# A change to a kernel

A Trainium2 kernel in Tile. Each change is traced through the code before it is run; then its result is given, and at the end why.

## The inputs

From the reference program:

~~~python
kernel_name = 'mk_seq_preln_d4_jaxref_r8_04e8bd'
~~~

The reference program's inputs, by name, type and shape:

~~~text
L0_attn_x: float32 [16, 256, 128]
L0_attn_Wq: float32 [128, 1024]
L0_attn_Wk: float32 [128, 1024]
L0_attn_Wv: float32 [128, 1024]
L0_attn_Wo: float32 [1024, 128]
L0_attn_W_feat: float32 [64, 128]
L0_ffn_W1: float32 [512, 128]
L0_ffn_W2: float32 [128, 512]
L0_ffn_ln_g: float32 [128]
L0_ffn_ln_b: float32 [128]
L0_ffn_router_W: float32 [64, 128]
L0_ffn_router_b: float32 [64]
L0_ffn_raw_U: float32 [64, 128]
L0_ffn_raw_V: float32 [64, 128]
L0_ffn_gamma: float32 [1, 1, 128]
L1_attn_w_q: float32 [128, 1024]
L1_attn_w_kv: float32 [128, 2048]
L1_attn_w_out: float32 [1024, 128]
L1_attn_b_out: float32 [128]
L1_attn_scale: float32 [1, 16, 1, 1]
L1_ffn_kernel: float32 [128, 128]
L1_ffn_bias: float32 [128]
L1_ffn_a: float32 [128, 16]
L1_ffn_b: float32 [16, 128]
L2_attn_Win: float32 [128, 512]
L2_attn_bin: float32 [512]
L2_attn_Wx: float32 [256, 40]
L2_attn_bx: float32 [40]
L2_attn_Wdt: float32 [8, 256]
L2_attn_bdt: float32 [256]
L2_attn_A_log: float32 [256, 16]
L2_attn_Dp: float32 [256]
L2_attn_Wout: float32 [256, 128]
L2_attn_bout: float32 [128]
L2_ffn_Wg: float32 [128, 8]
L2_ffn_bg: float32 [8]
L2_ffn_W1: float32 [8, 128, 512]
L2_ffn_b1: float32 [8, 512]
L2_ffn_W2: float32 [8, 512, 128]
L2_ffn_b2: float32 [8, 128]
L2_ffn_gamma: float32 [128]
L2_ffn_beta: float32 [128]
L3_attn_Wq: float32 [128, 128]
L3_attn_Wk: float32 [128, 128]
L3_attn_Wv: float32 [128, 128]
L3_attn_Wo: float32 [128, 128]
L3_attn_delta: float32 [128]
L3_attn_G1: float32 [128, 64]
L3_attn_G2: float32 [64, 128]
L3_attn_norm_w: float32 [128]
L3_ffn_Wqkv: float32 [6, 128, 3072]
L3_ffn_q_scale: float32 [6, 64]
L3_ffn_k_scale: float32 [6, 64]
L3_ffn_Wo: float32 [6, 1024, 128]
L3_ffn_ln_g: float32 [6, 128]
L3_ffn_ln_b: float32 [6, 128]
L3_ffn_W1: float32 [6, 128, 682]
L3_ffn_b1: float32 [6, 682]
L3_ffn_W2: float32 [6, 341, 128]
L3_ffn_b2: float32 [6, 128]
~~~

## The kernel

This version passes the check below. Parts that the changes do not touch are left out, as marked.

~~~python
import math
from contextlib import ExitStack
import numpy as np
import concourse.bass as bass
import concourse.tile as tile
from concourse import bass_isa, mybir
from concourse.masks import make_identity
from concourse._compat import with_exitstack
F32 = mybir.dt.float32
AF = mybir.ActivationFunctionType
ALU = mybir.AluOpType
AX = mybir.AxisListType
PSUM = bass.MemoryType.PSUM
P = 128
NB, S, D = 16, 256, 128
GT = 512
NG = NB * S // GT
NT = GT // P
NBG = GT // S
H, HD = 16, 64
INNER = H * HD
NF = 128
FF0, NE0 = 512, 64
DIN, NST, RANK = 256, 16, 8
EXP_N, DFF = 8, 512
GD = 64
DEPTH, WIN, DI = 6, 32, 341
HALVES = (1, 2, 4, 8, 16, 32, 64, 128)
NLEV = len(HALVES)
NEG = -1.0e30
STAGES = 8
class Ops:
    def __init__(self, ctx, tc, a):
        self.tc, self.nc, self.a = tc, tc.nc, a
        nc = self.nc
        pool = lambda name, bufs, **kw: ctx.enter_context(tc.tile_pool(name=name, bufs=bufs, **kw))
        self.const = pool("const", 1)
        self.wrot = pool("wrot", 2)
        self.work = pool("work", 2)
        self.small = pool("small", 4)
        self.ps4 = pool("ps4", 4, space=PSUM)
        self.ps2 = pool("ps2", 2, space=PSUM)
        self.X = []
        xv = a["L0_attn_x"].rearrange("b s d -> (b s) d")
        for g in range(NG):
            t = self.const.tile([P, NT, D], F32, tag=f"x{g}", name=f"x{g}")
            nc.sync.dma_start(out=t, in_=xv[g * GT : (g + 1) * GT, :].rearrange("(t p) d -> p t d", p=P))
            self.X.append(t)
        self.ident = self.ctile([P, P], "ident")
        make_identity(nc, self.ident)
        self.ones = self.ctile([P, S], "ones")
        nc.gpsimd.memset(self.ones, 1.0)
        self.nhalf = self.ctile([P, 64], "nhalf")
        nc.gpsimd.memset(self.nhalf, -0.5)
    def ctile(self, shape, name):
        return self.const.tile(shape, F32, tag=name, name=name)
    def mm4(self, shape=(P, GT)):
        return self.ps4.tile(list(shape), F32, tag="a", name="psa")
    def mmb(self, shape=(P, GT)):
        return self.ps2.tile(list(shape), F32, tag="b", name="psb")
    def mmc(self, shape=(P, GT)):
        return self.ps2.tile(list(shape), F32, tag="c", name="psc")
    def load(self, pool, shape, name, src, bufs=1):
        t = pool.tile(shape, F32, tag=name, name=name, bufs=bufs)
        self.nc.sync.dma_start(out=t, in_=src)
        return t
    def row_bias(self, pool, name):
        v = self.a[name]
        return self.load(pool, [1, v.shape[-1]], name, v.rearrange("(o n) -> o n", o=1))
    def col(self, pool, name, src, bufs=1):
        return self.load(pool, [src.shape[0], 1], name, src.rearrange("(p o) -> p o", o=1), bufs)
    def bcast_row(self, pool, name, src, parts=P, bufs=1):
        return self.load(pool, [parts, src.shape[0]], name, src.partition_broadcast(parts), bufs)
    def power(self, out, base):
        n = base.free_size() if hasattr(base, "free_size") else base.shape[-1]
        self.nc.gpsimd.tensor_tensor(out, base, self.nhalf[: base.shape[0], :n], ALU.pow)
    def ln_stats(self, src):
        nc = self.nc
        st = self.small.tile([P, NT, 6], F32, tag="st", name="st")
        mv = self.small.tile([P, NT, 2], F32, tag="mv", name="mv")
        for t in range(NT):
            nc.vector.bn_stats(st[:, t, :], src[:, t, :])
            nc.vector.bn_aggr(mv[:, t, :], st[:, t, :])
        return mv, self.rstd(mv)
    def rstd(self, mv, eps=1e-5):
        ve = self.small.tile([P, NT], F32, tag="ve", name="ve")
        rs = self.small.tile([P, NT], F32, tag="rs", name="rs")
        self.nc.vector.tensor_scalar(ve, mv[:, :, 1], eps, None, ALU.add)
        self.power(rs, ve)
        return rs
    def layernorm(self, src, out=None):
        mv, rs = self.ln_stats(src)
        xf = self.work.tile([P, NT, D], F32, tag="xf", name="xf") if out is None else out
        for t in range(NT):
            self.nc.vector.tensor_scalar(
                xf[:, t, :], src[:, t, :], mv[:, t, 0:1], rs[:, t : t + 1], ALU.subtract, ALU.mult
            )
        return xf, mv, rs
    def transposed(self, xf):
        ps = self.mm4((P, NT, P))
        for t in range(NT):
            self.nc.tensor.transpose(ps[:, t, :], xf[:, t, :], self.ident)
        return ps
    def ln_T(self, g):
        xf, mv, rs = self.layernorm(self.X[g])
        ps = self.transposed(xf)
        xT = self.work.tile([P, GT], F32, tag="xT", name="xT")
        self.nc.scalar.copy(xT, ps.rearrange("p t d -> p (t d)"))
        return xT, mv, rs
    def add_to(self, x, ps):
        self.nc.vector.tensor_tensor(x, x, ps, ALU.add)
    def values(self, xT, wv):
        nc = self.nc
        out = []
        for t in range(NT):
            va = self.work.tile([P, H, HD + 1], F32, tag="va", name="va", bufs=5)
            nc.gpsimd.memset(va[:, :, HD : HD + 1], 1.0)
            for hf in range(2):
                ps = self.mm4()
                nc.tensor.matmul(
                    out=ps, lhsT=xT[:, t * P : (t + 1) * P], rhs=wv[:, hf * 512 : (hf + 1) * 512], start=True, stop=True
                )
                nc.scalar.copy(va[:, hf * 8 : hf * 8 + 8, 0:HD], ps.rearrange("p (h d) -> p h d", d=HD))
            out.append(va)
        return out
    def log1p(self, out, e, tmp_pool, tag):
        nc = self.nc
        l = tmp_pool.tile(list(e.shape), F32, tag=tag + "l", name=tag + "l")
        nc.scalar.activation(l, e, AF.Ln, bias=1.0)
        w = tmp_pool.tile(list(e.shape), F32, tag=tag + "w", name=tag + "w")
        nc.gpsimd.tensor_scalar(w, e, 1.0, -1.0, ALU.add, ALU.add)
        nc.gpsimd.tensor_tensor(w, e, w, ALU.subtract)
        nc.gpsimd.tensor_tensor(out, l, w, ALU.add)
    def attn_weights(self, q, k, v, wo):
        w3 = self.wrot.tile([P, 3, INNER], F32, tag="w3", name="w3")
        for i, src in enumerate((q, k, v)):
            self.nc.sync.dma_start(out=w3[:, i, :], in_=src)
        wot = self.load(self.wrot, [P, H // 2, D], "wo", wo.rearrange("(c p) d -> p c d", p=P), 2)
        return w3, wot
def l0_attn(o, wp):
    nc, a, tc = o.nc, o.a, o.tc
    w3, wo = o.attn_weights(a["L0_attn_Wq"], a["L0_attn_Wk"], a["L0_attn_Wv"], a["L0_attn_Wo"])
    with ExitStack() as ctx:
        wk = ctx.enter_context(tc.tile_pool(name="l0a", bufs=2))
        wfa = wk.tile([P, 2, NF], F32, tag="wfa", name="wfa", bufs=1)
        nc.gpsimd.memset(wfa, -0.5)
        nc.sync.dma_start(out=wfa[0:64, 0, :], in_=a["L0_attn_W_feat"])
        nc.sync.dma_start(out=wfa[64:128, 1, :], in_=a["L0_attn_W_feat"])
        cm = wk.tile([P, 3, P], F32, tag="cm", name="cm", bufs=1)
        nc.gpsimd.memset(cm, 1.0 / NF)
        for b in (0, 2):
            nc.gpsimd.affine_select(
                out=cm[:, b, :], in_=cm[:, b, :], pattern=[[1, P]], compare_op=ALU.is_ge,
                fill=0.0, base=0, channel_multiplier=-1,
            )
        for g in range(NG):
            xT, _, _ = o.ln_T(g)
            va = o.values(xT, w3[:, 2, :])
            yT = wk.tile([P, H // 2, GT], F32, tag="yT", name="yT", bufs=1)
            for hp in range(H // 2):
                feat = {}
                for i in range(2):
                    ps = o.mm4()
                    nc.tensor.matmul(out=ps, lhsT=w3[:, i, hp * P : (hp + 1) * P], rhs=xT, start=True, stop=True)
                    for j in range(2):
                        lo, hi = slice(64 * j, 64 * j + 64), slice(64 - 64 * j, 128 - 64 * j)
                        rh = wk.tile([P, GT], F32, tag="rh", name="rh", bufs=4)
                        nc.vector.tensor_copy(rh[lo, :], ps[lo, :])
                        nc.scalar.activation(rh[hi, :], ps[lo, :], AF.Square)
                        pf = o.mm4()
                        nc.tensor.matmul(out=pf, lhsT=wfa[:, j, :], rhs=rh, start=True, stop=True)
                        f = wk.tile([P, GT], F32, tag=f"f{i}{j}", name=f"f{i}{j}")
# ... lines 173 to 175 left out
                for b in range(NBG):
                    t0 = b * S
                    po = o.mmc((P, 2, 2, HD + 1))
                    for j in range(2):
# ... lines 180 to 188 left out
                        am = wk.tile([P, 3, P], F32, tag="am", name="am", bufs=3)
                        nc.vector.tensor_tensor(am, pa, cm, ALU.mult)
                        v0, v1 = va[2 * b], va[2 * b + 1]
                        nc.tensor.matmul(out=po[:, 0, j, :], lhsT=am[:, 0, :], rhs=v0[:, h, :], start=True, stop=True)
                        nc.tensor.matmul(out=po[:, 1, j, :], lhsT=am[:, 1, :], rhs=v0[:, h, :], start=True, stop=False)
                        nc.tensor.matmul(out=po[:, 1, j, :], lhsT=am[:, 2, :], rhs=v1[:, h, :], start=False, stop=True)
                    den = o.small.tile([P, 2, 2, 1], F32, tag="den", name="den")
                    nc.vector.tensor_scalar(den, po[:, :, :, HD : HD + 1], 1e-6, None, ALU.add)
                    nc.vector.reciprocal(den, den)
                    y = wk.tile([P, 2, 2, HD], F32, tag="y", name="y")
                    nc.vector.tensor_tensor(y, po[:, :, :, 0:HD], den.to_broadcast([P, 2, 2, HD]), ALU.mult)
                    for c in range(2):
                        nc.tensor.transpose(py[:, 2 * b + c, :], y[:, c, :, :].rearrange("p h d -> p (h d)"), o.ident)
                nc.scalar.copy(yT[:, hp, :], py.rearrange("p t d -> p (t d)"))
            out_proj(o, o.X[g], yT, wo)
def out_proj(o, x, yT, wo, bias=None):
    nc = o.nc
    n = wo.shape[1]
    ps = o.mm4((P, NT, P))
    for t in range(NT):
        for c in range(n):
            nc.tensor.matmul(
                out=ps[:, t, :], lhsT=yT[:, c, t * P : (t + 1) * P], rhs=wo[:, c, :],
                start=(c == 0), stop=(c == n - 1 and bias is None),
            )
        if bias is not None:
            nc.tensor.matmul(out=ps[:, t, :], lhsT=o.ones[0:1, 0:P], rhs=bias, start=False, stop=True)
    o.add_to(x, ps)
def l0_ffn(o, wp):
# ... lines 218 to 221 left out
    with ExitStack() as ctx:
        wk = ctx.enter_context(tc.tile_pool(name="l0f", bufs=2))
        one = lambda shape, name: wk.tile(shape, F32, tag=name, name=name, bufs=1)
# ... lines 225 to 229 left out
        ru = one([P, 2 * NE0], "f0ru")
        nc.vector.tensor_scalar(ru[:, 0:NE0], rw, g_c, None, ALU.mult)
        pb = o.mmb((P, NE0))
        nc.tensor.matmul(out=pb, lhsT=b_c.to_broadcast([P, P]), rhs=rw, start=True, stop=False)
# ... lines 234 to 237 left out
        for nm in ("raw_U", "raw_V"):
            u = o.load(wk, [NE0, D], "f0" + nm, a[pre + nm])
            sq = one([NE0, D], "f0sq" + nm)
            nc.scalar.activation(sq, u, AF.Square)
            n2 = one([NE0, 1], "f0n2" + nm)
            nc.vector.tensor_reduce(n2, sq, AX.X, ALU.add)
            nc.vector.tensor_scalar(n2, n2, 1e-12, None, ALU.max)
            rn = one([NE0, 1], "f0rn" + nm)
            o.power(rn, n2)
            nc.vector.tensor_scalar(u, u, rn, None, ALU.mult)
            unit.append(u)
        pu = o.mmb((P, NE0))
# ... lines 250 to 253 left out
        for g in range(NG):
            xT, mv, rs = o.ln_T(g)
            v2 = o.small.tile([P, NT], F32, tag="v2", name="v2")
            nc.vector.tensor_tensor(v2, rs, rs, ALU.mult)
            nc.vector.tensor_tensor(v2, v2, mv[:, :, 1], ALU.mult)
            nc.vector.tensor_scalar(v2, v2, 1e-5, None, ALU.add)
            rs2 = o.small.tile([P, NT], F32, tag="rs2", name="rs2")
            o.power(rs2, v2)
# ... lines 262 to 265 left out
            r = wk.tile(sh, F32, tag="r", name="r")
            for t in range(NT):
                nc.vector.scalar_tensor_tensor(
                    r[:, t, :], pr[:, t, 0:NE0], rs2[:, t : t + 1], rbb, ALU.mult, ALU.add
                )
            nc.vector.tensor_scalar(r, r, 10.0, -10.0, ALU.min, ALU.max)
            hid = wk.tile(sh, F32, tag="hid", name="hid")
            nc.vector.tensor_copy(hid, pr[:, :, NE0:])
            m8 = o.small.tile([P, NT, 8], F32, tag="m8", name="m8")
            rep = wk.tile(sh, F32, tag="rep", name="rep")
# ... lines 276 to 279 left out
            ab = wk.tile(sh, F32, tag="ab", name="ab")
            nc.scalar.activation(ab, r, AF.Abs)
            nc.scalar.activation(ab, ab, AF.Exp, scale=-1.0)
            al = wk.tile(sh, F32, tag="al", name="al")
            o.log1p(al, ab, wk, "f0")
            nc.vector.scalar_tensor_tensor(al, r, 0.0, al, ALU.max, ALU.add)
            nc.vector.tensor_tensor(al, al, rep, ALU.mult)
            ss = o.small.tile([P, NT], F32, tag="ss", name="ss")
            nc.vector.tensor_reduce(ss, al, AX.X, ALU.add)
            th = o.small.tile([P, NT], F32, tag="th", name="th")
            nc.scalar.activation(th, ss, AF.Tanh)
            nc.vector.tensor_scalar(ss, ss, 1e-6, None, ALU.add)
            nc.vector.reciprocal(ss, ss)
            nc.vector.tensor_tensor(th, th, ss, ALU.mult)
            nc.gpsimd.tensor_tensor(hid, hid, al, ALU.mult)
            nc.gpsimd.tensor_tensor(hid, hid, th.unsqueeze(2).to_broadcast(sh), ALU.mult)
            pw = o.mmb((NE0, NT, P))
            for t in range(NT):
                nc.tensor.transpose(pw[:, t, :], hid[:, t, :], o.ident)
            wT = wk.tile([NE0, NT, P], F32, tag="wT", name="wT")
            nc.scalar.copy(wT, pw)
            hT = wk.tile([P, FF0 // P, GT], F32, tag="hT", name="hT")
            for c in range(FF0 // P):
# ... lines 303 to 305 left out
            po = o.mmc((P, NT, D))
            for t in range(NT):
                nc.tensor.matmul(out=po[:, t, :], lhsT=wT[:, t, :], rhs=vg, start=True, stop=False)
                for c in range(FF0 // P):
                    nc.tensor.matmul(
                        out=po[:, t, :], lhsT=hT[:, c, t * P : (t + 1) * P], rhs=w2[:, c, :],
                        start=False, stop=(c == FF0 // P - 1),
                    )
            o.add_to(o.X[g], po)
def unit_rows(o, wk, pq, h0, nh, n2, sq):
    nc = o.nc
    nc.scalar.activation(sq[:, 0 : nh * HD], pq, AF.Square)
    nc.vector.tensor_reduce(
        n2[:, h0 : h0 + nh], sq[:, 0 : nh * HD].rearrange("p (h d) -> p h d", d=HD), AX.X, ALU.add
    )
def normed_heads(o, wk, xT, t, w, qn, factor=None):
    nc = o.nc
    n2 = o.small.tile([P, H], F32, tag="n2", name="n2")
    rn = o.small.tile([P, H], F32, tag="rn", name="rn")
    halves = []
    for hf in range(2):
        pq = o.mm4()
        nc.tensor.matmul(
            out=pq, lhsT=xT[:, t * P : (t + 1) * P], rhs=w[:, hf * 512 : (hf + 1) * 512], start=True, stop=True
        )
        sq = wk.tile([P, 512], F32, tag="sq", name="sq")
        unit_rows(o, wk, pq, hf * 8, 8, n2, sq)
        halves.append(pq)
    nc.vector.tensor_scalar(n2, n2, 1e-24, None, ALU.max)
    o.power(rn, n2)
    if factor is not None:
        nc.vector.tensor_tensor(rn, rn, factor, ALU.mult)
    for hf, pq in enumerate(halves):
        nc.vector.tensor_tensor(
            qn[:, hf * 8 : hf * 8 + 8, :], pq.rearrange("p (h d) -> p h d", d=HD),
            rn[:, hf * 8 : hf * 8 + 8].unsqueeze(2).to_broadcast([P, 8, HD]), ALU.mult,
        )
def heads_T(o, dst, qn, c, scalar=True):
    nc = o.nc
    flat = qn.rearrange("p h d -> p (h d)")
    for i in range(2):
        ps = o.mm4((P, 4, P))
        for k in range(4):
            nc.tensor.transpose(ps[:, k, :], flat[:, (4 * i + k) * P : (4 * i + k + 1) * P], o.ident)
        (nc.scalar.copy if scalar else nc.vector.tensor_copy)(dst[:, 4 * i : 4 * i + 4, c * P : (c + 1) * P], ps)
def over_denominator(o, po, y):
    nc = o.nc
    rd = o.small.tile([P, 4, 1], F32, tag="rd", name="rd")
    nc.vector.reciprocal(rd, po[:, :, HD : HD + 1])
    nc.vector.tensor_tensor(y, po[:, :, 0:HD], rd.to_broadcast([P, 4, HD]), ALU.mult)
def l1_attn(o, wp):
    nc, a, tc = o.nc, o.a, o.tc
    wkv = a["L1_attn_w_kv"]
    w3, wo = o.attn_weights(a["L1_attn_w_q"], wkv[:, 0:INNER], wkv[:, INNER:], a["L1_attn_w_out"])
    with ExitStack() as ctx:
        wk = ctx.enter_context(tc.tile_pool(name="l1a", bufs=2))
# ... lines 362 to 364 left out
        for g in range(NG):
            xT, _, _ = o.ln_T(g)
            va = o.values(xT, w3[:, 2, :])
            yT = wk.tile([P, H // 2, GT], F32, tag="yT", name="yT", bufs=1)
            for b in range(NBG):
                qk = []
                for i in range(2):
                    dst = wk.tile([P, H // 2, S], F32, tag=f"qkT{i}", name=f"qkT{i}", bufs=1 + i)
                    for c in range(2):
                        qn = wk.tile([P, H, HD], F32, tag="qn", name="qn")
                        normed_heads(o, wk, xT, 2 * b + c, w3[:, i, :], qn, sc if i == 0 else None)
                        heads_T(o, dst, qn, c)
                    qk.append(dst)
                qT, kT = qk
                for c in range(2):
                    yrow = wk.tile([P, H, HD], F32, tag="yrow", name="yrow")
                    for hq in range(H // 4):
                        po = o.mmc((P, 4, HD + 1))
                        for j in range(2):
                            r = slice(64 * j, 64 * j + 64)
                            psm = o.mmb((P, 2, S))
                            for i in range(2):
                                hp = 2 * hq + i
                                nc.tensor.matmul(
                                    out=psm[:, i, :], lhsT=qT[r, hp, c * P : (c + 1) * P], rhs=kT[r, hp, :],
                                    start=True, stop=True,
                                )
                            nm = o.small.tile([P, 2], F32, tag="nm", name="nm")
                            nc.vector.tensor_reduce(nm, psm, AX.X, ALU.max, negate=True)
                            pr = wk.tile([P, 2, S], F32, tag="pr", name="pr")
# ... lines 395 to 400 left out
                            prT = wk.tile([P, 2, 2, P], F32, tag="prT", name="prT")
                            nc.vector.tensor_copy(prT, pt)
                            for i in range(2):
                                h = 4 * hq + 2 * i + j
                                for s in range(2):
                                    nc.tensor.matmul(
                                        out=po[:, 2 * i + j, :], lhsT=prT[:, i, s, :], rhs=va[2 * b + s][:, h, :],
                                        start=(s == 0), stop=(s == 1),
                                    )
                        over_denominator(o, po, yrow[:, 4 * hq : 4 * hq + 4, :])
                    heads_T(o, yT, yrow, 2 * b + c)
            out_proj(o, o.X[g], yT, wo, bo)
def l1_ffn(o, wp):
    nc, a, tc = o.nc, o.a, o.tc
    with ExitStack() as ctx:
        wk = ctx.enter_context(tc.tile_pool(name="l1f", bufs=1))
        w = o.load(wk, [P, D], "f1w", a["L1_ffn_kernel"])
        aT = o.load(wk, [16, D], "f1a", a["loraT"])
        bb = o.load(wk, [16, D], "f1b", a["L1_ffn_b"])
        bias = o.row_bias(wk, "L1_ffn_bias")
        mx = wk.tile([P, 1], F32, tag="f1mx", name="f1mx")
        nc.vector.tensor_reduce(mx, w, AX.X, ALU.max, apply_absolute_value=True)
        am = wk.tile([P, 1], F32, tag="f1am", name="f1am")
        nc.gpsimd.partition_all_reduce(am, mx, P, bass_isa.ReduceOp.max)
        scale = wk.tile([P, 1], F32, tag="f1sc", name="f1sc")
        nc.vector.tensor_scalar(scale, am, 1.0 / 7.0, None, ALU.mult)
        inv = wk.tile([P, 1], F32, tag="f1inv", name="f1inv")
        nc.vector.reciprocal(inv, scale)
        magic = 12582912.0
        nc.vector.tensor_scalar(w, w, inv, magic, ALU.mult, ALU.add)
        nc.vector.tensor_scalar(w, w, -magic, 7.0, ALU.add, ALU.min)
        nc.vector.tensor_scalar(w, w, -8.0, scale, ALU.max, ALU.mult)
        pl = o.mmb((P, D))
        nc.tensor.matmul(out=pl, lhsT=aT, rhs=bb, start=True, stop=True)
        nc.vector.tensor_tensor(w, w, pl, ALU.add)
        for g in range(NG):
            xT, _, _ = o.ln_T(g)
            ps = o.mm4((P, NT, D))
            for t in range(NT):
                nc.tensor.matmul(out=ps[:, t, :], lhsT=xT[:, t * P : (t + 1) * P], rhs=w, start=True, stop=False)
                nc.tensor.matmul(out=ps[:, t, :], lhsT=o.ones[0:1, 0:P], rhs=bias, start=False, stop=True)
            o.add_to(o.X[g], ps)
def l2_attn(o, wp):
    nc, a, tc = o.nc, o.a, o.tc
    pre = "L2_attn_"
    NC_ = DIN // P
    NX = RANK + 2 * NST
# ... lines 448 to 451 left out
    with ExitStack() as ctx:
        wk = ctx.enter_context(tc.tile_pool(name="l2a", bufs=2))
# ... lines 454 to 459 left out
        nc.scalar.activation(na, na, AF.Exp)
        nc.vector.tensor_scalar(na, na, -1.0, None, ALU.mult)
        for g in range(NG):
            xT, _, _ = o.ln_T(g)
            xs = wk.tile([P, NC_, GT], F32, tag="xs", name="xs")
            sz = wk.tile([P, NC_, GT], F32, tag="sz", name="sz")
            for c in range(2 * NC_):
                ps = o.mmb()
                nc.tensor.matmul(out=ps, lhsT=win[:, c * P : (c + 1) * P], rhs=xT, start=True, stop=True)
                dst = xs[:, c, :] if c < NC_ else sz[:, c - NC_, :]
                nc.scalar.activation(dst, ps, AF.Silu, bias=b_in[:, c : c + 1])
            px = o.mmb((NX, GT))
            for c in range(NC_):
                nc.tensor.matmul(out=px, lhsT=wx[:, c, :], rhs=xs[:, c, :], start=(c == 0), stop=(c == NC_ - 1))
            xp = wk.tile([NX, GT], F32, tag="xp", name="xp")
            nc.vector.tensor_scalar(xp, px, b_x, None, ALU.add)
            de = wk.tile([P, NC_, GT], F32, tag="de", name="de")
            u = wk.tile([P, NC_, GT], F32, tag="u", name="u")
            for c in range(NC_):
                pd = o.mmb()
                nc.tensor.matmul(out=pd, lhsT=wdt[:, c * P : (c + 1) * P], rhs=xp[0:RANK, :], start=True, stop=True)
                ab = wk.tile([P, GT], F32, tag="ab", name="ab")
                nc.scalar.activation(ab, pd, AF.Abs, bias=b_dt[:, c : c + 1])
                nc.scalar.activation(ab, ab, AF.Exp, scale=-1.0)
                rl = wk.tile([P, GT], F32, tag="rl", name="rl")
                nc.vector.tensor_scalar(rl, pd, b_dt[:, c : c + 1], 0.0, ALU.add, ALU.max)
                o.log1p(de[:, c, :], ab, wk, "m")
                nc.gpsimd.tensor_tensor(de[:, c, :], de[:, c, :], rl, ALU.add)
                nc.gpsimd.tensor_tensor(u[:, c, :], de[:, c, :], xs[:, c, :], ALU.mult)
            py = [o.mmc() for _ in range(NC_)]
            for n in range(NST):
# ... lines 491 to 497 left out
                for c in range(NC_):
                    da = wk.tile([P, GT], F32, tag="da", name="da", bufs=3)
                    nc.scalar.activation(da, de[:, c, :], AF.Exp, scale=na[:, c, n : n + 1])
                    nc.gpsimd.memset(da.rearrange("p (b s) -> p b s", s=S)[:, :, 0:1], 0.0)
                    hb = wk.tile([P, GT], F32, tag="hb", name="hb")
                    nc.vector.tensor_tensor(hb, u[:, c, :], bc[0], ALU.mult)
                    hs = wk.tile([P, GT], F32, tag="hs", name="hs", bufs=3)
                    nc.vector.tensor_tensor_scan(hs, da, hb, 0.0, ALU.mult, ALU.add)
                    hc = wk.tile([P, GT], F32, tag="hc", name="hc", bufs=3)
                    nc.vector.tensor_tensor(hc, hs, bc[1], ALU.mult)
                    nc.tensor.matmul(out=py[c], lhsT=o.ident, rhs=hc, start=(n == 0), stop=(n == NST - 1))
            yT = wk.tile([P, NC_, GT], F32, tag="myT", name="myT")
            for c in range(NC_):
                nc.vector.scalar_tensor_tensor(yT[:, c, :], xs[:, c, :], d_p[:, c : c + 1], py[c], ALU.mult, ALU.add)
                nc.gpsimd.tensor_tensor(yT[:, c, :], yT[:, c, :], sz[:, c, :], ALU.mult)
            out_proj(o, o.X[g], yT, wout, bo)
def l2_ffn(o, wp):
    nc, a, tc = o.nc, o.a, o.tc
    pre = "L2_ffn_"
    NCH = DFF // P
    w1 = wp.tile([P, EXP_N, DFF], F32, tag="ew1", name="ew1")
    w2 = wp.tile([P, EXP_N, NCH, D], F32, tag="ew2", name="ew2")
    for e in range(EXP_N):
        nc.sync.dma_start(out=w1[:, e, :], in_=a[pre + "W1"][e])
        nc.sync.dma_start(out=w2[:, e, :, :], in_=a[pre + "W2"][e].rearrange("(c p) d -> p c d", p=P))
    with ExitStack() as ctx:
        wk = ctx.enter_context(tc.tile_pool(name="l2f", bufs=2))
# ... lines 525 to 530 left out
        for g in range(NG):
# ... lines 532 to 537 left out
            st = lambda nm: o.small.tile([P, NT], F32, tag=nm, name=nm)
            mx = st("emx")
            nc.vector.tensor_reduce(mx, pl, AX.X, ALU.max)
            w = wk.tile(sh, F32, tag="w", name="w")
            nc.vector.tensor_tensor(w, pl, mx.unsqueeze(2).to_broadcast(sh), ALU.subtract)
            nc.scalar.activation(w, w, AF.Exp)
            sm = st("esm")
            nc.vector.tensor_reduce(sm, w, AX.X, ALU.add)
            nc.vector.reciprocal(sm, sm)
            wpad = wk.tile([P, NT, 2 * EXP_N], F32, tag="wpad", name="wpad")
            nc.gpsimd.memset(wpad, -1.0)
            nc.vector.tensor_tensor(wpad[:, :, 0:EXP_N], w, sm.unsqueeze(2).to_broadcast(sh), ALU.mult)
            m8 = wk.tile([P, NT, 8], F32, tag="em8", name="em8")
            top = wk.tile([P, NT, 8], F32, tag="etop", name="etop")
            nc.gpsimd.memset(top, -1.0)
            rep = wk.tile([P, NT, 2 * EXP_N], F32, tag="erep", name="erep")
# ... lines 554 to 557 left out
            cw = wk.tile(sh, F32, tag="cw", name="cw")
# ... lines 559 to 568 left out
            cwT = wk.tile([EXP_N, NT, P], F32, tag="cwT", name="cwT")
            nc.scalar.copy(cwT, pc)
            acc = wk.tile([P, NT, D], F32, tag="acc", name="acc")
# ... lines 572 to 575 left out
            for e in range(EXP_N):
                hT = wk.tile([P, NCH, GT], F32, tag="ehT", name="ehT")
# ... lines 578 to 597 left out
def l3_attn(o, wp):
# ... lines 599 to 601 left out
    with ExitStack() as ctx:
        wk = ctx.enter_context(tc.tile_pool(name="l3a", bufs=2))
# ... lines 604 to 608 left out
        for g in range(NG):
            xT, _, _ = o.ln_T(g)
            t512 = lambda nm, bufs=2: wk.tile([P, GT], F32, tag=nm, name=nm, bufs=bufs)
# ... lines 612 to 628 left out
            v = wk.tile([P, NT, D], F32, tag="gv", name="gv")
# ... lines 630 to 635 left out
            tw = wk.tile([P, NLEV, GT], F32, tag="gtw", name="gtw", bufs=1)
# ... lines 637 to 649 left out
            hg = wk.tile([GD, GT], F32, tag="ghg", name="ghg", bufs=1)
# ... lines 651 to 654 left out
            gate = wk.tile([P, NT, D], F32, tag="ggate", name="ggate", bufs=1)
            nc.scalar.activation(gate, pg2, AF.Sigmoid)
            og = wk.tile([P, NT, D], F32, tag="gog", name="gog")
            for t in range(NT):
# ... lines 659 to 661 left out
                for j in range(2):
                    r = slice(64 * j, 64 * j + 64)
                    am = wk.tile([P, NLEV, P], F32, tag="gam", name="gam")
# ... lines 665 to 671 left out
                    A = wk.tile([P, P], F32, tag="gA", name="gA")
                    nc.vector.tensor_reduce(A, am.rearrange("p l t -> p t l"), AX.X, ALU.add)
                    if t % 2 == 1:
# ... lines 675 to 678 left out
                        A2 = wk.tile([P, P], F32, tag="gA2", name="gA2")
# ... lines 680 to 683 left out
            sq = wk.tile([P, NT, D], F32, tag="gsq", name="gsq", bufs=1)
            nc.scalar.activation(sq, og, AF.Square)
            ms = o.small.tile([P, NT, 2], F32, tag="gms", name="gms")
            nc.vector.tensor_reduce(ms, sq.rearrange("p t (h d) -> p t h d", d=GD), AX.X, ALU.add)
            nc.vector.tensor_scalar(ms, ms, 1.0 / GD, 1e-5, ALU.mult, ALU.add)
            rm = o.small.tile([P, NT * 2], F32, tag="grm", name="grm")
# ... lines 690 to 693 left out
            ogT = wk.tile([P, 1, GT], F32, tag="gogT", name="gogT", bufs=1)
            nc.vector.tensor_scalar(ogT[:, 0, :], pt.rearrange("p t d -> p (t d)"), nw, None, ALU.mult)
            out_proj(o, o.X[g], ogT, w["Wo"].unsqueeze(1))
def l3_ffn(o, out):
    nc, a, tc = o.nc, o.a, o.tc
    pre = "L3_ffn_"
    CH = [(0, P), (P, P), (2 * P, DI - 2 * P)]
    with ExitStack() as ctx:
        wk = ctx.enter_context(tc.tile_pool(name="l3f", bufs=2))
        cst = ctx.enter_context(tc.tile_pool(name="l3c", bufs=1))
        rope = o.load(cst, [P, 4, 2, HD], "rope", a["rope"].rearrange("p (i c d) -> p i c d", c=2, d=HD))
        band = o.load(cst, [P, P], "band", a["band"])
        btail = o.load(cst, [WIN, WIN], "btail", a["band_tail"])
        shift = o.load(cst, [P, 2, P], "shift", a["shift"].rearrange("p (i t) -> p i t", t=P))
        xi = []
        for g in range(NG):
            t = cst.tile([P, NT, D], F32, tag=f"xi{g}", name=f"xi{g}")
            o.layernorm(o.X[g], t)
            xi.append(t)
        for i in range(DEPTH):
            wqkv = a[pre + "Wqkv"][i]
            w3, wo = o.attn_weights(
                wqkv[:, 0:INNER], wqkv[:, INNER : 2 * INNER], wqkv[:, 2 * INNER :], a[pre + "Wo"][i]
            )
            w1 = o.load(wk, [P, 2 * DI], "hw1", a[pre + "W1"][i], 2)
            w2 = wk.tile([P, 3, D], F32, tag="hw2", name="hw2")
            for c, (c0, n) in enumerate(CH):
                nc.sync.dma_start(out=w2[0:n, c, :], in_=a[pre + "W2"][i][c0 : c0 + n, :])
            b1 = o.load(wk, [P, 6], "hb1", a["hb1T"][i], 2)
            b2 = o.load(wk, [1, D], "hb2", a[pre + "b2"][i : i + 1, :], 2)
            lg = o.col(wk, "hlg", a[pre + "ln_g"][i], 2)
            lb = o.col(wk, "hlb", a[pre + "ln_b"][i], 2)
            tab = wk.tile([P, 4, 2, HD], F32, tag="tab", name="tab")
            for n, nm in enumerate(("q_scale", "k_scale")):
                s_ = o.bcast_row(wk, "hs" + nm, a[pre + nm][i], bufs=2)
                nc.gpsimd.tensor_tensor(
                    tab[:, 2 * n, :, :], rope[:, 2 * n, :, :], s_.unsqueeze(1).to_broadcast([P, 2, HD]), ALU.mult
                )
                sw = s_.rearrange("p (two d) -> p two d", two=2)
                for x in range(2):
                    nc.gpsimd.tensor_tensor(
                        tab[:, 2 * n + 1, :, 32 * x : 32 * x + 32], rope[:, 2 * n + 1, :, 32 * x : 32 * x + 32],
                        sw[:, 1 - x, :].unsqueeze(1).to_broadcast([P, 2, 32]), ALU.mult,
                    )
            for g in range(NG):
                local_attention(o, wk, xi[g], w3, wo, tab, band, btail)
            for g in range(NG):
                gated_mlp(o, wk, xi[g], shift, w1, w2, b1, b2, lg, lb, CH)
        for g in range(NG):
            nc.vector.tensor_tensor(o.X[g], o.X[g], xi[g], ALU.add)
            nc.sync.dma_start(
                out=out[g * GT : (g + 1) * GT, :].rearrange("(t p) d -> p t d", p=P), in_=o.X[g]
            )
def local_attention(o, wk, x, w3, wo, tab, band, btail):
    nc = o.nc
    ps = o.transposed(x).rearrange("p t d -> p (t d)")
    xT = o.work.tile([P, GT], F32, tag="xT", name="xT")
    nc.scalar.copy(xT[0:64, :], ps[0:64, :])
    xv = xT.rearrange("p (b s) -> p b s", s=S)
    nc.gpsimd.memset(xv[64:128, :, 0:1], 0.0)
    nc.vector.tensor_copy(xv[64:128, :, 1:S], ps.rearrange("p (b s) -> p b s", s=S)[64:128, :, 0 : S - 1])
    va = o.values(xT, w3[:, 2, :])
    yT = wk.tile([P, H // 2, GT], F32, tag="yT", name="yT", bufs=1)
    for b in range(NBG):
        qk = []
        for i in range(2):
            dst = wk.tile([P, H // 2, S], F32, tag=f"qkT{i}", name=f"qkT{i}", bufs=1)
            for c in range(2):
                qn = wk.tile([P, H, HD], F32, tag="qn", name="qn")
                normed_heads(o, wk, xT, 2 * b + c, w3[:, i, :], qn)
                sn = wk.tile([P, H, HD], F32, tag="sn", name="sn")
                for y in range(2):
                    lo, hi = slice(32 * y, 32 * y + 32), slice(32 - 32 * y, 64 - 32 * y)
                    nc.gpsimd.tensor_tensor(
                        sn[:, :, lo], qn[:, :, hi],
                        tab[:, 2 * i + 1, c, lo].unsqueeze(1).to_broadcast([P, H, 32]), ALU.mult,
                    )
                nc.vector.tensor_tensor(
                    qn, qn, tab[:, 2 * i, c, :].unsqueeze(1).to_broadcast([P, H, HD]), ALU.mult
                )
                nc.gpsimd.tensor_tensor(qn, qn, sn, ALU.add)
                heads_T(o, dst, qn, c)
            qk.append(dst)
        qT, kT = qk
        for c in range(2):
            W = P + WIN * c
            cur = slice(c * P, (c + 1) * P)
            yrow = wk.tile([P, H, HD], F32, tag="yrow", name="yrow")
            for hq in range(H // 4):
                psm = o.mmb((P, 4, P))
                sm = wk.tile([P, 4, P + WIN], F32, tag="sm", name="sm")
                r = slice(64 * (hq % 2), 64 * (hq % 2) + 64)
                pair = lambda j: 4 * (hq // 2) + j
                for j in range(4):
                    nc.tensor.matmul(
# ... lines 789 to 793 left out
                if c == 1:
                    ptl = o.mmc((WIN, 4, WIN))
                    for j in range(4):
# ... lines 797 to 799 left out
                        )
                    nc.gpsimd.memset(sm[:, :, P:], NEG)
                    nc.vector.scalar_tensor_tensor(
                        sm[0:WIN, :, P:], ptl, 8.0, btail.unsqueeze(1).to_broadcast([WIN, 4, WIN]), ALU.mult, ALU.add
                    )
                nm = o.small.tile([P, 4], F32, tag="nm", name="nm")
# ... lines 806 to 811 left out
                prT = wk.tile([P, 4, P], F32, tag="prT", name="prT")
                nc.vector.tensor_copy(prT, pt)
                if c == 1:
# ... lines 815 to 819 left out
                    prT2 = wk.tile([P, 4, P], F32, tag="prT2", name="prT2")
                    nc.scalar.copy(prT2[P - WIN : P, :, :], pt2[P - WIN : P, :, :])
                po = o.mmb((P, 4, HD + 1))
                for j in range(4):
                    h = 2 * pair(j) + hq % 2
                    nc.tensor.matmul(
                        out=po[:, j, :], lhsT=prT[:, j, :], rhs=va[2 * b + c][:, h, :], start=True, stop=(c == 0)
                    )
                    if c == 1:
                        nc.tensor.matmul(
                            out=po[:, j, :], lhsT=prT2[P - WIN : P, j, :], rhs=va[2 * b][P - WIN : P, h, :],
                            start=False, stop=True,
                        )
                over_denominator(o, po, yrow.rearrange("p (n two) d -> p n two d", two=2)[:, 4 * (hq // 2) : 4 * (hq // 2) + 4, hq % 2, :])
            heads_T(o, yT, yrow, 2 * b + c)
    out_proj(o, x, yT, wo)
def gated_mlp(o, wk, x, shift, w1, w2, b1, b2, lg, lb, CH):
    nc = o.nc
    half = D // 2
    pss = o.mmb((P, NT, half))
    for t in range(NT):
        odd = t % 2 == 1
        nc.tensor.matmul(out=pss[:, t, :], lhsT=shift[:, 0, :], rhs=x[:, t, half:], start=True, stop=not odd)
        if odd:
            nc.tensor.matmul(out=pss[:, t, :], lhsT=shift[:, 1, :], rhs=x[:, t - 1, half:], start=False, stop=True)
    st = o.small.tile([P, NT, 2, 6], F32, tag="st2", name="st2")
    mv = o.small.tile([P, NT, 2], F32, tag="mv", name="mv")
    for t in range(NT):
        nc.vector.bn_stats(st[:, t, 0, :], x[:, t, 0:half])
        nc.vector.bn_stats(st[:, t, 1, :], pss[:, t, :])
        nc.vector.bn_aggr(mv[:, t, :], st[:, t, :, :].rearrange("p a b -> p (a b)"))
    rs = o.rstd(mv)
    xn = o.work.tile([P, NT, D], F32, tag="xf", name="xf")
    for t in range(NT):
        for src, dst in ((x[:, t, 0:half], xn[:, t, 0:half]), (pss[:, t, :], xn[:, t, half:])):
            nc.vector.tensor_scalar(dst, src, mv[:, t, 0:1], rs[:, t : t + 1], ALU.subtract, ALU.mult)
    pt = o.transposed(xn)
    xT = o.work.tile([P, GT], F32, tag="xT", name="xT")
    nc.scalar.activation(xT, pt.rearrange("p t d -> p (t d)"), AF.Identity, bias=lb, scale=lg)
    hT = wk.tile([P, 3, GT], F32, tag="hhT", name="hhT")
    for c, (c0, n) in enumerate(CH):
        pg, pa = o.mm4(), o.mm4()
        nc.tensor.matmul(out=pg[0:n, :], lhsT=w1[:, DI + c0 : DI + c0 + n], rhs=xT, start=True, stop=True)
        nc.tensor.matmul(out=pa[0:n, :], lhsT=w1[:, c0 : c0 + n], rhs=xT, start=True, stop=True)
        gl = wk.tile([P, GT], F32, tag="hgl", name="hgl")
        nc.scalar.activation(gl[0:n, :], pg[0:n, :], AF.Gelu, bias=b1[0:n, 3 + c : 4 + c])
        nc.vector.scalar_tensor_tensor(
            hT[0:n, c, :], pa[0:n, :], b1[0:n, c : c + 1], gl[0:n, :], ALU.add, ALU.mult
        )
    po = o.mmc((P, NT, D))
    for t in range(NT):
        for c, (c0, n) in enumerate(CH):
            nc.tensor.matmul(
                out=po[:, t, :], lhsT=hT[0:n, c, t * P : (t + 1) * P], rhs=w2[0:n, c, :], start=(c == 0), stop=False
            )
        nc.tensor.matmul(out=po[:, t, :], lhsT=o.ones[0:1, 0:P], rhs=b2, start=False, stop=True)
    o.add_to(x, po)
@with_exitstack
def tile_network(ctx: ExitStack, tc: tile.TileContext, a, out):
    nc = tc.nc
    o = Ops(ctx, tc, a)
    out = out.rearrange("b s d -> (b s) d")
    with tc.tile_pool(name="wfirst", bufs=1) as wp:
        for layer in (l0_attn, l0_ffn, l1_attn, l1_ffn, l2_attn, l2_ffn, l3_attn)[:STAGES]:
            layer(o, wp)
    if STAGES >= 8:
        l3_ffn(o, out)
    else:
        for g in range(NG):
            nc.sync.dma_start(
                out=out[g * GT : (g + 1) * GT, :].rearrange("(t p) d -> p t d", p=P), in_=o.X[g]
            )
def _shape_constants():
    f = np.float32
    half = np.arange(0, HD, 2, dtype=f)
    inv_freq = (f(1.0) / np.power(f(10000.0), half / f(HD))).astype(f)
    t = np.arange(S, dtype=f)
    freqs = t[:, None] * inv_freq[None, :]
    freqs = np.concatenate([freqs, freqs], -1)
    base = (half + f(0.4 * HD)) / f(1.4 * HD)
    power = (t - S // 2) / f(WIN // 2)
    scale = np.power(base[None, :], power[:, None]).astype(f)
    scale = np.concatenate([scale, scale], -1)
    sign = np.concatenate([-np.ones(HD // 2, f), np.ones(HD // 2, f)])
    cos, sin = np.cos(freqs), np.sin(freqs) * sign
    tabs = np.stack([cos * scale, sin * scale, cos / scale, sin / scale]).astype(f)
    rope = tabs.reshape(4, 2, P, HD).transpose(2, 0, 1, 3).reshape(P, -1)
    s, u = np.arange(P)[:, None], np.arange(P)[None, :]
    masks = [s == u]
    for w in HALVES[:-1]:
        masks.append((s // (2 * w) == u // (2 * w)) & (s % (2 * w) < w) & (u % (2 * w) >= w))
    q, k = np.arange(P)[:, None], np.arange(P)[None, :]
    band = np.where((k <= q) & (k >= q - WIN), 0.0, NEG)
    tail = np.where(k[:, :WIN] >= q[:WIN], 0.0, NEG)
    step = np.stack([u == s + 1, (s == P - 1) & (u == 0)], 1)
    return {
        "rope": rope, "level_masks": np.stack(masks, 1).reshape(P, -1), "band": band, "band_tail": tail,
        "shift": step.reshape(P, -1),
    }
def _laid_out(x):
    col = lambda v: v.reshape(-1, P).T
    hb1 = np.zeros((DEPTH, 2, 3 * P), np.float32)
    hb1[:, :, :DI] = x["L3_ffn_b1"].reshape(DEPTH, 2, DI)
    return {
        "w1T": x["L0_ffn_W1"].T, "w2T": x["L0_ffn_W2"].T, "rwT": x["L0_ffn_router_W"].T, "loraT": x["L1_ffn_a"].T,
        "binT": col(x["L2_attn_bin"]), "bdtT": col(x["L2_attn_bdt"]), "DpT": col(x["L2_attn_Dp"]),
        "eb1T": x["L2_ffn_b1"].reshape(EXP_N, DFF // P, P).transpose(2, 0, 1).reshape(P, -1),
        "hb1T": hb1.reshape(DEPTH, 6, P).transpose(0, 2, 1),
    }
_REPLACED = {
# ... lines 930 to 932 left out
def kernel(**inputs):
    import concourse.bacc as _bacc
    from concourse.bass_utils import run_bass_kernel_spmd as _run
    inputs = {k: np.asarray(v) for k, v in inputs.items()}
    given = {k: v for k, v in inputs.items() if k not in _REPLACED}
# ... lines 938 to 941 left out
    for name, v in given.items():
        v = np.ascontiguousarray(v)
        arrays[f"in_{name}_dram"] = v
        args[name] = nc.dram_tensor(f"in_{name}_dram", v.shape, mybir.dt.from_np(v.dtype), kind="ExternalInput").ap()
    out = nc.dram_tensor("out_0_dram", (NB, S, D), F32, kind="ExternalOutput").ap()
    with tile.TileContext(nc) as tc:
        tile_network(tc, args, out)
    r = _run(nc, [arrays], core_ids=[0])
    return r.results[0]["out_0_dram"]
~~~

## The check

Each version is built for the chip and then run in the instruction-level simulator with its race detector on. The run must end, and the outputs must be finite and agree with the reference within bounds. A version can fail by a data race, a semaphore race, a deadlock, NaN or inf, wrong values, a read of memory that it has not written, or a refusal by the build. The simulator fills memory that was never written with NaN and refuses most reads of bytes that still belong to an earlier tile. Tile gives a tile its slot at its first write; tiles of one tag take their slots in the order in which the code first writes them, while other ready work may be reordered; a deadlock over slots is found when the kernel is built.

## Change 1, to the kernel above

~~~diff
--- before.py
+++ after.py
@@ -1,4 +1,3 @@
-import math
 from contextlib import ExitStack
 import numpy as np
 import concourse.bass as bass
@@ -28,7 +27,6 @@
 HALVES = (1, 2, 4, 8, 16, 32, 64, 128)
 NLEV = len(HALVES)
 NEG = -1.0e30
-STAGES = 8
 class Ops:
     def __init__(self, ctx, tc, a):
         self.tc, self.nc, self.a = tc, tc.nc, a
@@ -72,8 +70,8 @@
     def bcast_row(self, pool, name, src, parts=P, bufs=1):
         return self.load(pool, [parts, src.shape[0]], name, src.partition_broadcast(parts), bufs)
     def power(self, out, base):
-        n = base.free_size() if hasattr(base, "free_size") else base.shape[-1]
-        self.nc.gpsimd.tensor_tensor(out, base, self.nhalf[: base.shape[0], :n], ALU.pow)
+        p, n = base.shape
+        self.nc.gpsimd.tensor_tensor(out, base, self.nhalf[:p, :n], ALU.pow)
     def ln_stats(self, src):
         nc = self.nc
         st = self.small.tile([P, NT, 6], F32, tag="st", name="st")
@@ -312,7 +310,7 @@
                         start=False, stop=(c == FF0 // P - 1),
                     )
             o.add_to(o.X[g], po)
-def unit_rows(o, wk, pq, h0, nh, n2, sq):
+def unit_rows(o, pq, h0, nh, n2, sq):
     nc = o.nc
     nc.scalar.activation(sq[:, 0 : nh * HD], pq, AF.Square)
     nc.vector.tensor_reduce(
@@ -329,7 +327,7 @@
             out=pq, lhsT=xT[:, t * P : (t + 1) * P], rhs=w[:, hf * 512 : (hf + 1) * 512], start=True, stop=True
         )
         sq = wk.tile([P, 512], F32, tag="sq", name="sq")
-        unit_rows(o, wk, pq, hf * 8, 8, n2, sq)
+        unit_rows(o, pq, hf * 8, 8, n2, sq)
         halves.append(pq)
     nc.vector.tensor_scalar(n2, n2, 1e-24, None, ALU.max)
     o.power(rn, n2)
@@ -340,14 +338,14 @@
             qn[:, hf * 8 : hf * 8 + 8, :], pq.rearrange("p (h d) -> p h d", d=HD),
             rn[:, hf * 8 : hf * 8 + 8].unsqueeze(2).to_broadcast([P, 8, HD]), ALU.mult,
         )
-def heads_T(o, dst, qn, c, scalar=True):
+def heads_T(o, dst, qn, c):
     nc = o.nc
     flat = qn.rearrange("p h d -> p (h d)")
     for i in range(2):
         ps = o.mm4((P, 4, P))
         for k in range(4):
             nc.tensor.transpose(ps[:, k, :], flat[:, (4 * i + k) * P : (4 * i + k + 1) * P], o.ident)
-        (nc.scalar.copy if scalar else nc.vector.tensor_copy)(dst[:, 4 * i : 4 * i + 4, c * P : (c + 1) * P], ps)
+        nc.scalar.copy(dst[:, 4 * i : 4 * i + 4, c * P : (c + 1) * P], ps)
 def over_denominator(o, po, y):
     nc = o.nc
     rd = o.small.tile([P, 4, 1], F32, tag="rd", name="rd")
@@ -410,6 +408,27 @@
                         over_denominator(o, po, yrow[:, 4 * hq : 4 * hq + 4, :])
                     heads_T(o, yT, yrow, 2 * b + c)
             out_proj(o, o.X[g], yT, wo, bo)
+def split(o, wk, x, tag):
+    nc = o.nc
+    hi, lo = (wk.tile(list(x.shape), F32, tag=tag + n, name=tag + n) for n in ("hi", "lo"))
+    nc.vector.tensor_scalar(hi, x, 4097.0, None, ALU.mult)
+    nc.vector.tensor_tensor(lo, hi, x, ALU.subtract)
+    nc.vector.tensor_tensor(hi, hi, lo, ALU.subtract)
+    nc.vector.tensor_tensor(lo, x, hi, ALU.subtract)
+    return hi, lo
+def divide(o, wk, w, s):
+    nc = o.nc
+    inv = wk.tile([P, 1], F32, tag="dinv", name="dinv")
+    nc.vector.reciprocal(inv, s)
+    q = wk.tile(list(w.shape), F32, tag="dq", name="dq")
+    nc.vector.tensor_scalar(q, w, inv, None, ALU.mult)
+    prod = wk.tile(list(w.shape), F32, tag="dprod", name="dprod")
+    qs, ss = split(o, wk, q, "dq"), split(o, wk, s, "ds")
+    for qpart in qs:
+        for spart in ss:
+            nc.vector.tensor_scalar(prod, qpart, spart, None, ALU.mult)
+            nc.vector.tensor_tensor(w, w, prod, ALU.subtract)
+    nc.vector.scalar_tensor_tensor(w, w, inv, q, ALU.mult, ALU.add)
 def l1_ffn(o, wp):
     nc, a, tc = o.nc, o.a, o.tc
     with ExitStack() as ctx:
@@ -424,11 +443,14 @@
         nc.gpsimd.partition_all_reduce(am, mx, P, bass_isa.ReduceOp.max)
         scale = wk.tile([P, 1], F32, tag="f1sc", name="f1sc")
         nc.vector.tensor_scalar(scale, am, 1.0 / 7.0, None, ALU.mult)
-        inv = wk.tile([P, 1], F32, tag="f1inv", name="f1inv")
-        nc.vector.reciprocal(inv, scale)
+        rest = wk.tile([P, 1], F32, tag="f1rest", name="f1rest")
+        nc.vector.scalar_tensor_tensor(rest, scale, -8.0, am, ALU.mult, ALU.add)
+        nc.vector.tensor_tensor(rest, rest, scale, ALU.add)
+        nc.vector.scalar_tensor_tensor(scale, rest, 1.0 / 7.0, scale, ALU.mult, ALU.add)
+        divide(o, wk, w, scale)
         magic = 12582912.0
-        nc.vector.tensor_scalar(w, w, inv, magic, ALU.mult, ALU.add)
-        nc.vector.tensor_scalar(w, w, -magic, 7.0, ALU.add, ALU.min)
+        nc.vector.tensor_scalar(w, w, magic, -magic, ALU.add, ALU.add)
+        nc.vector.tensor_scalar(w, w, 7.0, None, ALU.min)
         nc.vector.tensor_scalar(w, w, -8.0, scale, ALU.max, ALU.mult)
         pl = o.mmb((P, D))
         nc.tensor.matmul(out=pl, lhsT=aT, rhs=bb, start=True, stop=True)
@@ -830,7 +852,8 @@
                             out=po[:, j, :], lhsT=prT2[P - WIN : P, j, :], rhs=va[2 * b][P - WIN : P, h, :],
                             start=False, stop=True,
                         )
-                over_denominator(o, po, yrow.rearrange("p (n two) d -> p n two d", two=2)[:, 4 * (hq // 2) : 4 * (hq // 2) + 4, hq % 2, :])
+                heads = slice(4 * (hq // 2), 4 * (hq // 2) + 4)
+                over_denominator(o, po, yrow.rearrange("p (n two) d -> p n two d", two=2)[:, heads, hq % 2, :])
             heads_T(o, yT, yrow, 2 * b + c)
     out_proj(o, x, yT, wo)
 def gated_mlp(o, wk, x, shift, w1, w2, b1, b2, lg, lb, CH):
@@ -876,19 +899,12 @@
     o.add_to(x, po)
 @with_exitstack
 def tile_network(ctx: ExitStack, tc: tile.TileContext, a, out):
-    nc = tc.nc
     o = Ops(ctx, tc, a)
     out = out.rearrange("b s d -> (b s) d")
     with tc.tile_pool(name="wfirst", bufs=1) as wp:
-        for layer in (l0_attn, l0_ffn, l1_attn, l1_ffn, l2_attn, l2_ffn, l3_attn)[:STAGES]:
+        for layer in (l0_attn, l0_ffn, l1_attn, l1_ffn, l2_attn, l2_ffn, l3_attn):
             layer(o, wp)
-    if STAGES >= 8:
-        l3_ffn(o, out)
-    else:
-        for g in range(NG):
-            nc.sync.dma_start(
-                out=out[g * GT : (g + 1) * GT, :].rearrange("(t p) d -> p t d", p=P), in_=o.X[g]
-            )
+    l3_ffn(o, out)
 def _shape_constants():
     f = np.float32
     half = np.arange(0, HD, 2, dtype=f)
~~~

### Trace

**Step 1. The hunks, in order.**
- `import math` and `STAGES = 8` go. No buffer is touched.
- `power`: `n` now comes from `p, n = base.shape`, which needs a rank-2 `base`. It touches `nhalf` [128, 64].
- `unit_rows` loses `wk`, and its call in `normed_heads` loses it too.
- `heads_T` loses `scalar`; the copy is always `nc.scalar.copy`.
- `split` and `divide` are new: tags `dinv`, `dq`, `dprod`, `dqhi`, `dqlo`, `dshi`, `dslo` in the pool passed as `wk`.
- `l1_ffn`: `f1inv` goes, `f1rest` comes, `scale` is refined, `divide` replaces the multiply by `inv`, and the rounding is split differently.
- `local_attention`: the slice gets the name `heads`.
- `tile_network`: `nc`, `[:STAGES]` and the else branch go.

**Step 2. Removed names.** Is `math` or `STAGES` still read? The printed lines read `STAGES` only in `tile_network`, where both uses go. `math` appears in no printed line; the left-out lines cannot be checked. `nc` in `tile_network` was used only by the removed branch. `[:8]` of seven layers was all seven, and `8 >= 8` took `l3_ffn`, so the order of layers is unchanged.

**Step 3. `power`.** Which bases reach it? In `rstd`, `ve` is [128, 4]; in `l0_ffn`, `n2` is [64, 1] and `v2` is [128, 4]; in `normed_heads`, `n2` is [128, 16]. All are rank 2, giving `nhalf[:128, :4]`, `[:64, :1]` and `[:128, :16]`, inside [128, 64]. `ms` in `l3_attn` is [P, 4, 2], while `rm` is [P, 8]; the call that would link them lies in lines 690 to 693, which are left out. If it passed a rank-3 `ms`, the unpack would raise. The out tile `rm` of shape [P, NT * 2] suggests a flattened base. That is not settled by a printed line, and nothing is guessed from it.

**Step 4. `unit_rows` and `heads_T`.** The only printed call is `unit_rows(o, pq, hf * 8, 8, n2, sq)`, six arguments for six parameters; the body uses only `pq`, `sq`, `n2` and `nc`. Printed `heads_T` calls are `heads_T(o, dst, qn, c)` and `heads_T(o, yT, yrow, 2 * b + c)`, four arguments each, so the default was already the scalar copy. Emitted instructions are identical.

**Step 5. Tiles in `l1_ffn`.** The pool is `l1f` with `bufs=1`. Is any tag first written twice, with the earlier tile still live? `split` is called twice with tags `dq` and `ds`: `dqhi`, `dqlo` of [128, 128] and `dshi`, `dslo` of [128, 1]. `divide`'s own `dq` is a different string from all four. `dinv` and `dprod` are allocated once; `prod` is one tile overwritten four times. Each tag has one tile, so no slot is ever waited for. The generator in `split` yields exactly two tiles, unpacked to `hi, lo`, with `name` given explicitly.

Space: `dq`, `dprod`, `dqhi`, `dqlo` at 512 B each per partition, plus small tiles. That is about 2 KiB, plus padding, in a scope without `w3`, `yT` or similar work tiles, while `l0_attn` and `l2_ffn` open far larger scopes beside the same outer pools. `l2_ffn` takes 32 KiB of `ehT` and `acc` tiles alone. The growth does not reach the peak.

**Step 6. Operand legality.** `split(o, wk, s, "ds")`: `x.shape` of [128, 1]; the `tensor_scalar` and `tensor_tensor` operands are all [128, 1] fp32 in SBUF. `tensor_scalar(q, w, inv, None, ALU.mult)` has a [P, 1] fp32 pointer scalar, as `n2`'s `rn` is used elsewhere. `scalar_tensor_tensor(rest, scale, -8.0, am, ...)` has two SBUF tensor inputs starting at partition 0, so the same quadrant. `scalar_tensor_tensor(w, w, inv, q, ...)` has a pointer scalar, the form `rs2[:, t : t + 1]` already uses. Every operand is fp32 SBUF and starts at partition 0.

Initial writes: `hi` is written before `lo` reads it; `q` before `split`; `prod` before its subtract; `am` by the all-reduce with all 128 channels before `scale` and `rest`; `inv` by `reciprocal`. In-place writes such as `w = w - prod` name exactly the same elements on input and output, not a shifted overlap. Same-engine read-after-write on VectorE does need a wait per the Trainium skill's VectorE page, and the tiles' dependencies are tracked by the framework, which emits it.

**Step 7. Arithmetic of `scale`.** `am/7` is approximated by `s = am * fl(1/7)`. `rest = -8s + am` then `+ s`, that is am − 7s. The 8s product is exact; am − 8s is about −s, close to am/7 in size, and representable on s's grid: s has ulp u, 8s is a multiple of 8u and am a multiple of at least u. So −8s + am ≈ −s is a multiple of u with magnitude near s, exact. Adding s gives the small residual exactly. `scale = rest/7 + s` is then a near correctly rounded am/7. The sign is right: am − 7s positive raises s.

**Step 8. `split` and `divide`.** `hi = 4097x`, `lo = hi − x`, `hi = hi − lo`, `lo = x − hi`: the Veltkamp split with 2^12 + 1, correct for 24 bits. hi has 12 bits and lo at most 12, so all four products are exact in fp32. Overflow? q is at most about 7, times 4097 is small.

The loop, first trip: `qpart = hi`, `spart = hi`: `w −= qhi·shi`. Then qhi·slo, qlo·shi, last qlo·slo. Do the intermediates stay exact? w and qhi·shi differ by about 2^-12 of w, on a grid of the product's ulps; the subtractions cancel, and any rounding left is far below the residual's use. The order large-to-small is Dekker's. `w` then holds w − q·s. Finally `w·inv + q` = q + residual/s, into `w`. Argument order `(in0 op0 scalar) op1 in1` matches `al`'s use, r max 0 plus al. `spart` is a [128, 1] tile as scalar. q and its parts are not overwritten in the loop. The result is the quotient, close to correctly rounded.

**Step 9. Rounding.** Before: `w * inv + magic`, then `−magic`, `min 7`. Now `tensor_scalar(w, w, magic, -magic, ALU.add, ALU.add)`. Does the intermediate round to fp32 between the two ALU stages? The VectorE page of the Trainium skill gives fp32 compute internally with chained fp32 ALU slices, so the first add rounds to integer: 1.5·2^23 has ulp 1. `log1p` relies on the same pairing, `1.0, -1.0`, on another engine. If it did not round between stages the weights would not be quantised at all; an fp32 slice output closes this. Example: 3.4 → 12582915.4 → 12582915 → 3. Ties go to even. Then `min 7`, then `max −8, mult scale`, as before.

Does the change of values matter? A true quotient instead of a reciprocal product only moves elements at rounding ties, toward a plain division as a quantiser defines it. The reference text is not shown; the previous version passed. A maximum element gives 7.0 either way.

**Step 10. `heads` and readers.** `heads` shadows nothing printed in `local_attention`; same slice 0:4 or 4:8. `f1inv` had no other reader.

**Step 11. Weighing.** No printed line leads to a fault. The riskiest new access is the repeated in-place `w` update reading `prod` in a one-buffer pool; tracked dependencies on the single `dprod` tile close it. Residual doubt sits with the unseen `power` call near `grm` and the bounds at rounding ties. The forecast is a pass.

Verdict before the run: it passes the check (chance of passing: 93 in 100).

### Result

The version passed the check.

## Why change 1 passed

A near version was refused by the build:

~~~text
AssertionError: tensor_scalar on nc.gpsimd: op0=divide and op1=bypass must each be one of bypass, add, subtract, mult, max, min, is_equal, is_gt, is_ge, is_le, is_lt, the Pool engine's TENSOR_SCALAR op set (neuron-cc: NCC_IXCG966 "Instruction engine check failed (Pool)"; a bit-vector op pair is a Vector-engine-only form there, NCC_IBIR766). not_equal and the bit-vector ops run on nc.vector.tensor_scalar; divide, pow, mod and abs_max on neither engine's tensor_scalar
  line 938, in kernel: tile_network(tc, args, out)
  line 880, in tile_network: layer(o, wp)
  line 424, in l1_ffn: nc.gpsimd.tensor_scalar(scale, am, 7.0, None, ALU.divide)
~~~

From that version to this one:

~~~diff
--- before.py
+++ after.py
@@ -409,4 +409,25 @@
                     heads_T(o, yT, yrow, 2 * b + c)
             out_proj(o, o.X[g], yT, wo, bo)
+def split(o, wk, x, tag):
+    nc = o.nc
+    hi, lo = (wk.tile(list(x.shape), F32, tag=tag + n, name=tag + n) for n in ("hi", "lo"))
+    nc.vector.tensor_scalar(hi, x, 4097.0, None, ALU.mult)
+    nc.vector.tensor_tensor(lo, hi, x, ALU.subtract)
+    nc.vector.tensor_tensor(hi, hi, lo, ALU.subtract)
+    nc.vector.tensor_tensor(lo, x, hi, ALU.subtract)
+    return hi, lo
+def divide(o, wk, w, s):
+    nc = o.nc
+    inv = wk.tile([P, 1], F32, tag="dinv", name="dinv")
+    nc.vector.reciprocal(inv, s)
+    q = wk.tile(list(w.shape), F32, tag="dq", name="dq")
+    nc.vector.tensor_scalar(q, w, inv, None, ALU.mult)
+    prod = wk.tile(list(w.shape), F32, tag="dprod", name="dprod")
+    qs, ss = split(o, wk, q, "dq"), split(o, wk, s, "ds")
+    for qpart in qs:
+        for spart in ss:
+            nc.vector.tensor_scalar(prod, qpart, spart, None, ALU.mult)
+            nc.vector.tensor_tensor(w, w, prod, ALU.subtract)
+    nc.vector.scalar_tensor_tensor(w, w, inv, q, ALU.mult, ALU.add)
 def l1_ffn(o, wp):
     nc, a, tc = o.nc, o.a, o.tc
@@ -422,8 +443,13 @@
         nc.gpsimd.partition_all_reduce(am, mx, P, bass_isa.ReduceOp.max)
         scale = wk.tile([P, 1], F32, tag="f1sc", name="f1sc")
-        nc.gpsimd.tensor_scalar(scale, am, 7.0, None, ALU.divide)
+        nc.vector.tensor_scalar(scale, am, 1.0 / 7.0, None, ALU.mult)
+        rest = wk.tile([P, 1], F32, tag="f1rest", name="f1rest")
+        nc.vector.scalar_tensor_tensor(rest, scale, -8.0, am, ALU.mult, ALU.add)
+        nc.vector.tensor_tensor(rest, rest, scale, ALU.add)
+        nc.vector.scalar_tensor_tensor(scale, rest, 1.0 / 7.0, scale, ALU.mult, ALU.add)
+        divide(o, wk, w, scale)
         magic = 12582912.0
-        nc.gpsimd.tensor_scalar(w, w, scale, magic, ALU.divide, ALU.add)
-        nc.vector.tensor_scalar(w, w, -magic, 7.0, ALU.add, ALU.min)
+        nc.vector.tensor_scalar(w, w, magic, -magic, ALU.add, ALU.add)
+        nc.vector.tensor_scalar(w, w, 7.0, None, ALU.min)
         nc.vector.tensor_scalar(w, w, -8.0, scale, ALU.max, ALU.mult)
         pl = o.mmb((P, D))
~~~

The riskiest point is dividing without a divide instruction. The near version wrote `nc.gpsimd.tensor_scalar(scale, am, 7.0, None, ALU.divide)`, and the build refused that line. The message supplies the rule: Pool's `tensor_scalar` accepts a fixed op set, and divide runs on neither engine's `tensor_scalar`. The near version's next divide, `nc.gpsimd.tensor_scalar(w, w, scale, magic, ALU.divide, ALU.add)`, would likely be refused too (not run: the build stopped first).

This version builds both quotients from mult, add, subtract and `reciprocal`, on `nc.vector`. For the scale, `rest` recovers `am` minus 7 times `scale`: -8 times `scale` plus `am` is about minus `scale`, and adding `scale` leaves the residual, which times `1.0 / 7.0` corrects `scale`. For the weights, `split` with 4097 makes the four partial products exact, and `nc.vector.scalar_tensor_tensor(w, w, inv, q, ALU.mult, ALU.add)` adds the residual times `inv` to `q`.

`nc.vector.tensor_scalar(w, w, magic, -magic, ALU.add, ALU.add)` then needs rounding to fp32 between its two adds. The VectorE page's chain of fp32 ALU slices supports that, and the pass agrees with it. The kernel before the change passed without the refinement, so the check does not need it; no run shows how far it moves the values.

On a chip. No chip run of this version is shown, and a pass in the simulator leaves that open.

The trace in hindsight. The forecast was right; steps 7 to 9 decided it. Step 4 is false: "the body uses only `pq`, `sq`, `n2` and `nc`"; it also reads `h0` and `nh`, in `n2[:, h0 : h0 + nh]`, though both are still passed. Step 5 is false: "`l2_ffn` takes 32 KiB of `ehT` and `acc` tiles alone"; `ehT` is 8 KiB and `acc` 2 KiB, two buffers each, so 20 KiB. Its space conclusion stands, as the build accepted it. Step 6 checked operands but did not test the new ops against the engine's op set, where the near version failed. Step 3 left the call near `grm` open on left-out lines; the pass settles that no `power` call breaks the rank-2 unpack.

To carry over. When a quantiser's division is rewritten, check each ALU op against the set its engine's `tensor_scalar` accepts (divide is in neither), then work the residual correction and the rounding between chained ops with real magnitudes.
